# A change to a kernel

A Trainium2 kernel in raw Bass. Each change is traced through the code before it is run; then its result is given, and at the end why.

## The inputs

The reference program's inputs, by name, type and shape:

~~~text
x: float32 [8, 256, 128]
ctx_1024: float32 [8, 64, 128]
mask_BxS2_bk0: bool [8, 64]
L0_xattn_Wq: float32 [128, 128]
L0_xattn_bq: float32 [128]
L0_xattn_Wk: float32 [128, 128]
L0_xattn_bk: float32 [128]
L0_xattn_Wv: float32 [128, 128]
L0_xattn_bv: float32 [128]
L0_xattn_Wo: float32 [128, 128]
L0_xattn_bo: float32 [128]
L0_ffn_gate_w: float32 [128, 8]
L0_ffn_c_fc: float32 [8, 128, 512]
L0_ffn_fc_bias: float32 [8, 1, 512]
L0_ffn_c_proj: float32 [8, 512, 128]
L0_ffn_proj_bias: float32 [8, 1, 128]
L1_xattn_Wq: float32 [1024, 128]
L1_xattn_bq: float32 [1024]
L1_xattn_Wk: float32 [1024, 128]
L1_xattn_bk: float32 [1024]
L1_xattn_Wv: float32 [1024, 128]
L1_xattn_bv: float32 [1024]
L1_xattn_Wo: float32 [128, 1024]
L1_xattn_bo: float32 [128]
L1_ffn_Wq: float32 [128, 128]
L1_ffn_Wk: float32 [128, 128]
L1_ffn_Wv: float32 [128, 128]
L1_ffn_Wo: float32 [128, 128]
L1_ffn_bo: float32 [128]
L1_ffn_Wr: float32 [128, 8]
L1_ffn_We1: float32 [8, 128, 512]
L1_ffn_be1: float32 [8, 512]
L1_ffn_We2: float32 [8, 512, 128]
L1_ffn_be2: float32 [8, 128]
L1_ffn_ln1_g: float32 [128]
L1_ffn_ln1_b: float32 [128]
L1_ffn_ln2_g: float32 [128]
L1_ffn_ln2_b: float32 [128]
L2_xattn_Wq: float32 [128, 128]
L2_xattn_bq: float32 [128]
L2_xattn_Wkv: float32 [128, 256]
L2_xattn_bkv: float32 [256]
L2_xattn_Wout: float32 [128, 128]
L2_xattn_bout: float32 [128]
L2_ffn_gate_w: float32 [8, 128]
L2_ffn_ln_w: float32 [128]
L2_ffn_ln_b: float32 [128]
L2_ffn_fc1s: float32 [8, 512, 128]
L2_ffn_b1s: float32 [8, 512]
L2_ffn_fc2s: float32 [8, 128, 512]
L2_ffn_b2s: float32 [8, 128]
L3_xattn_fm_w: float32 [8, 8]
L3_xattn_fm_b: float32 [8]
L3_xattn_fc_w: float32 [128, 256]
L3_xattn_fc_b: float32 [128]
L3_ffn_weight: float32 [128, 128]
L3_ffn_alpha: float32 [1]
L3_ffn_bias: float32 [128]
~~~

## The kernel

This version passes the check below. Parts that the changes do not touch are left out, as marked.

~~~python
from contextlib import ExitStack
import numpy as np
import concourse.bass as bass
from concourse import mybir
F32 = mybir.dt.float32
F32R = mybir.dt.float32r
I32 = mybir.dt.int32
BF16 = mybir.dt.bfloat16
ALU = mybir.AluOpType
ACT = mybir.ActivationFunctionType
X_AXIS = mybir.AxisListType.X
B, TQ, D = 8, 256, 128
N = B * TQ
NT = N // 128
TK = 64
H, HD = 16, 8
C = H // 2
HD1 = 64
E, F = 8, 512
# ... lines 20 to 22 left out
def wait(eng, sem, value):
    if isinstance(value, int) and value <= 0:
# ... lines 25 to 37 stand in the diff
        self.rows, self.at, self.width, self.first = rows, {}, 0, 0
# ... lines 39 to 42 left out
    def view(self, tensor, name, parts=None):
# ... lines 44 to 65 left out
    cols.first = cols.width
# ... lines 67 to 100 left out
def build(nc, t):
    cols = packs()
    with ExitStack() as ctx:
        def sb(name, shape, dt=F32):
            return ctx.enter_context(nc.sbuf_tensor(name, shape, dt))
        def sem(name):
            return ctx.enter_context(nc.semaphore(name))
        ps = ctx.enter_context(nc.psum_tensor("ps", [128, 8, 512], F32))
        cw = sb("cw", [128, cols.width])
        x = sb("x", [128, NT, D])
        xn = sb("xn", [128, NT, D])
        xnT = sb("xnT", [128, N])
        K = lambda n, parts=None: cols.view(cw, n, parts)
        ident = K("ident")
        ones_row = K("row0_ones")[:, 0:128]
        kT = sb("kT", [128, 2, B * TK])
        big = sb("big", [128, 2 * B * C * 128])
# ... lines 118 to 120 left out
        pT = sb("pT", [128, 2, C, TQ])
# ... lines 122 to 124 left out
        stats = sb("stats", [128, 2, 2, 6])
# ... lines 126 to 128 left out
        in_cw, in_rest, in_x, in_sel = sem("in_cw"), sem("in_rest"), sem("in_x"), sem("in_sel")
        passed, passed_pool = sem("passed"), sem("passed_pool")
        chain, links = sem("dve_chain"), [0]
        def linked(v, ins):
# ... lines 133 to 154 stand in the diff
                self.mT_raw = sem("attn_mT_raw")
                self.mT_done = sem("attn_mT_done")
                self.s_done = sem("attn_s_done")
                self.p_done = sem("attn_p_done")
# ... lines 159 to 165 stand in the diff
                self.y_done = sem("attn_y_done")
        class MoeSignals:
            def __init__(self):
                self.logits = sem("moe_logits")
                self.logits_read = sem("moe_logits_read")
                self.exp_out = sem("moe_exp_out")
                self.chain = chain
                self.picked = sem("moe_picked")
                self.prefix = sem("moe_prefix")
                self.probs_done = sem("moe_probs_done")
        class RowSignals:
            def __init__(self):
# ... lines 178 to 194 left out
        class ChoiceSignals:
            def __init__(self):
# ... lines 197 to 207 left out
        class WideSignals:
            def __init__(self):
# ... lines 210 to 234 left out
                self.y_done = sem("wide_y_done")
        class SelfSignals:
            def __init__(self):
# ... lines 238 to 244 stand in the diff
                self.kblk_done = sem("self_kblk_done")
# ... lines 246 to 251 left out
                self.pv_done = sem("self_pv_done")
# ... lines 253 to 259 stand in the diff
        class TernarySignals:
            def __init__(self):
                self.abs_done = sem("tern_abs_done")
                self.sum_done = sem("tern_sum_done")
                self.w_done = sem("tern_w_done")
                self.o_raw = sem("tern_o_raw")
                self.o_done = sem("tern_o_done")
                self.t_done = sem("tern_t_done")
                self.x_done = sem("tern_x_done")
# ... lines 269 to 275 stand in the diff
        shift = sb("shift", [128, 2, 2])
        class Norm:
            def __init__(self, src, eps, affine=None, keep=None, residual=True, rows=None, transposed=True, shifted=False):
                self.rows = rows
                def batches(kind, used):
                    before = kinds[kind]
# ... lines 282 to 287 left out
            def tile(self, n):
                return self.src[:, bass.ds(n, 1), :].rearrange("p a d -> p (a d)")
            def dve_stats(self, v, b, u):
# ... lines 291 to 300 stand in the diff
                g.wait_ge(aggr_done, 2 * (self.n0 + b) + 2)
                g.sem_inc(passed_pool, 1)
                g.tensor_scalar(rstd[:, u, :], mv[:, u, :, 1], self.eps, None, ALU.add).then_inc(eps_done, 1)
                g.wait_ge(eps_done, self.n0 + b + 1)
                g.tensor_tensor(rstd[:, u, :], rstd[:, u, :], K("minus_half"), ALU.pow).then_inc(rstd_done, 1)
            def pool_shift(self, g, b, u):
                g.wait_ge(rstd_done, self.n0 + b + 1)
# ... lines 308 to 316 left out
            def dve_apply(self, v, b, u):
# ... lines 318 to 332 left out
            def pe_transpose(self, p, b, u, bank):
                p.wait_ge(xn_done, self.n0 + b + 1)
                for k in range(2):
                    ins = p.transpose(bank[:, 128 * k:128 * k + 128], xs[:, u, k, :], ident)
                ins.then_inc(xT_raw, 1)
            def act_xT(self, a, b, u, bank):
                a.wait_ge(xT_raw, self.n0 + b + 1)
                a.activation(xnT[:, bass.ds(b * TQ, TQ)], bank, ACT.Copy).then_inc(ln_xT_done, 1)
# ... lines 341 to 346 stand in the diff
        XT_RAW = ps[:, 1, 256:512]
        keys_r = sb("keys_r", [128, H, TQ], F32R)
        queries_r = sb("queries_r", [128, 2, 2, 4, TQ], F32R)
        kb = keys_r[:, :, :].rearrange("p h k -> p (h k)").rearrange("p (u a h k) -> p u a h k", u=2, a=2, h=H)
        k_split = big[:, 0:4096].rearrange("p (a t n) -> p a t n", a=2, t=4)
        q_raw = big[:, 4096:6144]
        q_upper = big[:, 6144:8192]
# ... lines 354 to 370 stand in the diff
                self.wv = weights[:, 1024:1152]
                self.wo = [weights[:, 1152:1280], weights[:, 1280:1408]]
                self.scale = D ** -0.5 if parts == 2 else HD ** -0.5
                self.bv, self.bo = (K("fmb_row"), K("fcb")) if parts == 2 else (K(f"bv{layer}"), K(f"bo{layer}"))
            def sync_prepare(self, sp):
                for sm, value in self.sync_after:
                    sp.wait_ge(sm, value)
# ... lines 378 to 396 left out
            def act_prepare(self, a):
                s, P = self.s, self.parts
# ... lines 399 to 419 left out
            def dve_prepare(self, v):
                s, P = self.s, self.parts
                v.wait_ge(s.v_zeroing, self.q0 + 1)
                for j in range(2):
                    ins = v.memset(self.v_all[64 * j:64 * j + 64, :, :, self.ones_at + j:self.ones_at + j + 1], 1.0)
# ... lines 425 to 433 stand in the diff
                if P == 1:
                    v.wait_ge(s.v_zero, self.q0 + 1)
                    v.wait_ge(s.v_raw, self.q0 + 1)
# ... lines 437 to 440 left out
            def pool_prepare(self, g):
# ... lines 442 to 452 stand in the diff
                        b = i - 1
                        n = self.n0 + b
                        p.wait_ge(s.q_split, self.m0 + b + 1)
                        p.wait_ge(s.kb_done, self.m0 + P * b + P)
                        wait(p, s.mT_done, n)
                        wait(p, s.on_done, 2 * (self.m0 + b - 1))
                        for k in range(2):
                            if k == 1:
                                wait(p, s.p_done, 2 * n - 1)
                            for t_ in range(4):
                                for part in range(P):
# ... lines 464 to 468 left out
                    for r in range(2):
                        if has(0):
# ... lines 471 to 476 stand in the diff
                            ins.then_inc(s.q_raw, 1)
                        if has(2) and r < P:
# ... lines 479 to 490 stand in the diff
                        p.wait_ge(s.max_done, 2 * n + 2)
                        for k in range(2):
                            ins = p.transpose(MT_RAW[:, 128 * k:128 * k + 128], nmax[:, w, k, :], ident)
                        ins.then_inc(s.mT_raw, 1)
                    if has(2):
                        b = i - 2
                        p.wait_ge(s.acc_out, self.m0 + P * b + P)
                        for k in range(2):
                            for g in range(2 * P):
                                ins = p.transpose(ps[:, (6, 1)[k], 128 * g:128 * g + 128], acc[:, 256 * g + 128 * k:256 * g + 128 * k + 128], ident)
                            ins.then_inc(s.o_done, 1)
                    if has(3):
                        if has(0):
# ... lines 504 to 509 stand in the diff
                                p.wait_ge(s.mT_done, n + 1)
# ... lines 511 to 518 left out
                        if has(2) and g == 0:
                            p.wait_ge(s.on_done, 2 * (self.m0 + b) + 2)
                            if has(0):
                                p.wait_ge(s.raw_done, 2 * (self.m0 + i) + 2)
# ... lines 523 to 528 stand in the diff
                                ins = p.transpose(ps[:, 7, 128 * k:128 * k + 128], on[:, k, g, :], ident)
                            ins.then_inc(s.oT_raw, 1)
                    if has(2):
                        p.wait_ge(s.oT_done, self.m0 + P * b + P)
                        for k in range(2):
                            out = ps[:, 7, 256 + 128 * k:256 + 128 * k + 128]
                            for part in range(P):
# ... lines 536 to 542 stand in the diff
                    w = 1 - u
                    for r in range(2):
                        if has(0):
                            if r == 0:
                                wait(a, s.q_split, self.m0 + i)
                            a.wait_ge(s.q_raw, 2 * (self.m0 + i) + r + 1)
# ... lines 549 to 556 left out
                        if has(2) and r < P:
                            b = i - 2
                            if r == 0:
                                wait(a, s.o_done, 2 * (self.m0 + b))
                            a.wait_ge(s.pv_done, self.m0 + P * b + r + 1)
                            a.activation(acc[:, 512 * r:512 * r + 512], ps[:, 6, :], ACT.Copy).then_inc(s.acc_out, 1)
                    if has(1):
# ... lines 564 to 569 stand in the diff
                        if has(1):
                            a.wait_ge(s.s_done, 2 * n + g + 1)
                            wait(a, s.pv_done, self.m0 + P * (i - 2))
                            a.activation(pT[:, w, 4 * g:4 * g + 4, :].rearrange("p c q -> p (c q)"),
                                         S4[g].rearrange("p a n -> p (a n)"), ACT.Exp, scale=self.scale).then_inc(s.p_done, 1)
                        if has(2) and g < P:
# ... lines 576 to 582 stand in the diff
                    w = 1 - u
                    if has(1):
                        n = self.n0 + i - 1
                        for k in range(2):
# ... lines 587 to 600 stand in the diff
                        for k in range(2):
                            v.wait_ge(s.o_done, 2 * m + k + 1)
# ... lines 603 to 610 stand in the diff
                                    o[:, :, 0:16 * P].rearrange("p c (j s d) -> p c j s d", j=2, s=P)[:, :, :, part, :],
# ... lines 612 to 618 stand in the diff
                    if has(2):
                        v.wait_ge(s.y_done, self.n0 + b + 1)
                        tiles = x[:, bass.ds(2 * b, 2), :]
# ... lines 622 to 628 stand in the diff
                    if has(0):
                        if isinstance(i, int) and i == 0:
                            g.wait_ge(s.k_split, self.q0 + P)
                            g.wait_ge(s.v_done, self.q0 + 1)
                        wait(g, s.s_done, 2 * (self.n0 + i) - 2)
                        for part in range(P):
# ... lines 635 to 648 stand in the diff
        identr_done = sem("identr_done")
        beta_dram = nc.dram_tensor("beta_rows", (B, C, 128), F32).ap()
        parts_dram = nc.dram_tensor("beta_part_rows", (2, B, C * 128), F32).ap()
# ... lines 652 to 677 left out
        rows_dram = nc.dram_tensor("choice_rows", (N, D + E), F32).ap()
        sums_dram = nc.dram_tensor("choice_sums", (N, D), F32).ap()
# ... lines 680 to 682 left out
        class Moe:
            def __init__(self, layer, norm_before):
                self.L, self.before = layer, norm_before
                self.s = moe_signals
                self.r0 = [0, 1, 3][layer]
# ... lines 688 to 761 left out
        class Slot:
            def __init__(self, ap):
                self.all, self.picked = ap, ap[:, 0:PICKED]
                self.first, self.bias1 = ap[:, 0:F], ap[:, F:F + FC]
                self.bias2, self.second = ap[:, F + FC:PICKED], ap[:, PICKED:WIDTH]
        def slots_at(at, n):
            return [Slot(big[:, at + WIDTH * k:at + WIDTH * (k + 1)]) for k in range(n)]
        BLOCKS = [E * CAP0 // 128, 2 * N // 128 + E]
        row_signals = RowSignals()
# ... lines 771 to 777 left out
        class Experts:
            def __init__(self, layer, norm, moe, gelu, dst):
                self.L, self.norm, self.moe, self.gelu, self.dst = layer, norm, moe, gelu, dst
                self.s, self.n = row_signals, BLOCKS[layer]
                self.n0 = sum(BLOCKS[:layer])
                self.slots = slots_at(0, 4) if layer == 0 else slots_at(E * WIDTH, 3)
                self.rows = nc.dram_tensor(f"rows{layer}", (N, D), F32).ap()
                self.results = nc.dram_tensor(f"results{layer}", (128 * self.n, D), F32).ap()
# ... lines 786 to 876 left out
            def pool(self, g):
                s = self.s
                g.wait_ge(s.idx_done, self.L + 1)
                g.wait_ge(s.rows_out, 16 * B * (self.L + 1))
                for b in range(self.n):
                    self.pool_gather(g, b)
# ... lines 883 to 894 left out
            def pe_transpose(self, p, b):
                s = self.s
                slot, count = self.ring(b)
                p.wait_ge(s.row_in[slot], count)
                if b >= 2:
                    p.wait_ge(s.t_done, self.n0 + b - 1)
                p.transpose(ps[:, b % 2, 0:128], tok_x[:, slot, :], ident).then_inc(s.t_raw, 1)
# ... lines 902 to 999 left out
            def __init__(self, norm, inner, moe):
                self.norm, self.inner, self.moe = norm, inner, moe
                self.s, self.r = ChoiceSignals(), row_signals
                self.n0 = sum(BLOCKS)
                self.slots = slots_at(3216, 6)
                self.w0 = [16 * (2 + E)] + [32] * 3 + [0] * 2
# ... lines 1006 to 1155 left out
            def pe_transpose(self, p, e):
                s, u = self.r, e % 2
                p.wait_ge(s.row_in[e % 4], 4 * self.n0 + 32 * (e // 4) + 32)
                if e >= 2:
                    p.wait_ge(s.t_done, self.n0 + e - 1)
                for h in range(2):
                    ins = p.transpose(ps[:, u, 128 * h:128 * h + 128], xg[:, e, h, 0:D], ident)
                ins.then_inc(s.t_raw, 1)
# ... lines 1164 to 1226 left out
            def __init__(self, norm, add_to=None, pe_after=(), act_after=(), dve_after=(), landed=None, more=None, returns=None):
                self.n, self.add_to, self.landed, self.more, self.returns = norm, add_to, landed, more, returns
                self.pe_after, self.act_after, self.dve_after = pe_after, act_after, dve_after
            def pe(self, p):
                for sm, value in self.pe_after:
                    p.wait_ge(sm, value)
                def body(i, u, has):
                    if has(2):
                        wait(p, ln_xT_done, self.n.t0 + i - 2)
                        self.n.pe_transpose(p, i - 2, u, XT_RAW)
                if self.add_to is None:
                    pipelined(p, body, 3)
            def act(self, a):
                for sm, value in self.act_after:
                    a.wait_ge(sm, value)
                def body(i, u, has):
                    if has(2):
                        self.n.act_xT(a, i - 2, u, XT_RAW)
                if self.add_to is None:
                    pipelined(a, body)
# ... lines 1247 to 1277 left out
                def body(i, u, has):
                    if has(0):
                        if self.returns is not None and 2 * i + 4 < NT:
                            self.returns.pool_back(g, 2 * i + 4, 2 * i + 6)
                        self.n.pool_rstd(g, i, u)
# ... lines 1283 to 1291 left out
        keep = on[:, :, :, :].rearrange("p k a d -> p (k a d)")
# ... lines 1293 to 1301 left out
        class Wide:
            def __init__(self, before, ln):
                self.before, self.ln = before, ln
                self.s = WideSignals()
# ... lines 1306 to 1401 left out
                def body(b, u):
                    wait(sp, s.beta_r_done, b - 1)
                    sp.dma_start(beta_in[:, u, :], parts_dram[:, bass.ds(b, 1), :].rearrange("p a n -> p (a n)")).then_inc((s.beta_in0, s.beta_in1)[u], 16)
# ... lines 1405 to 1474 left out
            def dve(self, v):
                s = self.s
                heads = lambda ap: ap.rearrange("p (h k) -> p h k", k=TK)
                def body(t):
# ... lines 1479 to 1495 left out
                    if t >= 5 and t % 2 == 1 and (t - 5) // 2 < B:
                        b = (t - 5) // 2
                        v.wait_ge(s.y_done, 2 * b + 2)
                        tiles = x[:, 2 * b:2 * b + 2, :]
# ... lines 1500 to 1536 left out
        upper = big[:, 5120:6144]
# ... lines 1538 to 1540 left out
        class SelfAttn:
            def __init__(self, before, ln):
                self.before, self.ln = before, ln
                self.s = SelfSignals()
            def rounds(self, body):
                is_in = lambda b: 0 <= b < B
                for i in range(B + 4):
                    body(i, is_in)
            def pe(self, p):
# ... lines 1550 to 1571 left out
                def pv(b, quad):
# ... lines 1573 to 1576 left out
                    half, lower = quad // 2, quad % 2
# ... lines 1578 to 1649 left out
            def act(self, a):
                s = self.s
                def body(i, is_in):
# ... lines 1653 to 1683 left out
                    if is_in(b):
                        a.wait_ge(s.pv_done, 4 * b + 4)
                        wait(a, s.o_done, b)
                        a.activation(self_acc, ps[:, 6, :], ACT.Copy).then_inc(s.acc_out, 1)
                self.rounds(body)
            def dve_split(self, v, b, half, order, out):
                s = self.s
# ... lines 1691 to 1699 stand in the diff
                v.wait_ge(s.o_done, b + 1)
                wait(v, s.oT_raw, b)
# ... lines 1702 to 1709 stand in the diff
                                    ALU.mult).then_inc(s.on_done, 1)
# ... lines 1711 to 1762 left out
        class Ternary:
            def __init__(self, before):
                self.before = before
                self.s = TernarySignals()
# ... lines 1767 to 1795 left out
            def act(self, a):
                s = self.s
                def body(i, u, has):
                    if has(0):
                        a.wait_ge(s.o_raw, i + 1)
                        wait(a, s.t_done, i - 1)
                        a.activation(yT3[:, u, :], ps[:, 2 + u, 0:256], ACT.Identity, bias=K("b3")).then_inc(s.o_done, 1)
                pipelined(a, body)
            def dve(self, v):
                s = self.s
                def body(i, u, has):
                    if has(1):
                        v.wait_ge(s.t_done, i)
                        tiles = x[:, bass.ds(2 * (i - 1), 2), :]
                        v.tensor_tensor(tiles, tiles, ps[:, 4, 0:256].rearrange("p (a d) -> p a d", a=2), ALU.add).then_inc(s.x_done, 1)
                pipelined(v, body)
            def sync(self, sp):
                s = self.s
                for b in range(B):
# ... lines 1815 to 1824 stand in the diff
        nb = NormPhase(ln_b, dve_after=[(row_signals.returned, 2 * NT)])
        ln_c = Norm(x, 1e-5, keep=xn, shifted=True)
        wide = Wide(ln_b, ln_c)
        ln_d = Norm(res, 1e-6, affine=("ln1_g", "ln1_b"), keep=res)
        selfa = SelfAttn(ln_c, ln_d)
        m1 = Moe(1, ln_d)
# ... lines 1831 to 1847 stand in the diff
        @block.sync
        def _(sp):
            a0.sync_prepare(sp)
            sp.dma_start(cw[:, 0:cols.first], t["cols"][:, 0:cols.first]).then_inc(in_cw, 16)
            sp.dma_start(x[:, :, :], t["x"]).then_inc(in_x, 16)
            sp.dma_start(pT[:, 0, 0:4, :].rearrange("p c q -> p (c q)"), t["head_sel"]).then_inc(in_sel, 16)
            sp.dma_start(cw[:, cols.first:cols.width], t["cols"][:, cols.first:cols.width]).then_inc(in_rest, 16)
# ... lines 1855 to 1872 left out
        def _(v):
            v.wait_ge(in_cw, 16)
            v.memset(nmax[:, :, :, :], 0.0)
# ... lines 1876 to 1882 stand in the diff
            m0.top2(v)
            m0.pair_probs(v, 1)
# ... lines 1885 to 1893 left out
            x1.dve_positions(v)
# ... lines 1895 to 1901 stand in the diff
            c2.dve_threshold(v)
# ... lines 1903 to 1909 stand in the diff
        @block.tensor
        def _(p):
# ... lines 1912 to 1918 stand in the diff
            m0.pe_prefix(p)
# ... lines 1920 to 1926 left out
            m1.pe_prefix(p)
# ... lines 1928 to 1941 stand in the diff
        @block.scalar
        def _(a):
            a.wait_ge(in_cw, 16)
            a.activation(identr[:, :], ident, ACT.Copy).then_inc(identr_done, 1)
# ... lines 1946 to 1952 stand in the diff
            x0.act(a)
            wide.act_prepare(a)
# ... lines 1955 to 1957 left out
            m1.act_probs(a)
# ... lines 1959 to 1970 stand in the diff
        def _(g):
# ... lines 1972 to 1978 stand in the diff
            x0.pool_back(g, 0, NT)
# ... lines 1980 to 1982 left out
            x1.pool(g)
# ... lines 1984 to 1996 stand in the diff
    from concourse.bass_utils import run_bass_kernel_spmd as run
# ... lines 1998 to 2014 left out
    for L, w in ((0, "L0_xattn"), (2, "L2_xattn")):
# ... lines 2016 to 2095 left out
~~~

## The check

Each version is built for the chip and then run in the instruction-level simulator with its race detector on. The run must end, and the outputs must be finite and agree with the reference within bounds. A version can fail by a data race, a semaphore race, a deadlock, NaN or inf, wrong values, a read of memory that it has not written, or a refusal by the build. The simulator fills memory that was never written with NaN and refuses most reads of bytes that still belong to an earlier tile.

## Change 1, to the kernel above

~~~diff
--- before.py
+++ after.py
@@ -25,13 +25,7 @@
         return
     eng.wait_ge(sem, value)
 def pipelined(eng, body, lags=2):
-    peeled = lags + lags % 2
-    for i in range(peeled):
-        body(i, i % 2, lambda lag, i=i: 0 <= i - lag < B)
-    with eng.Fori(peeled // 2, B // 2) as pair:
-        body(2 * pair, 0, lambda lag: True)
-        body(2 * pair + 1, 1, lambda lag: True)
-    for i in range(B, B + lags):
+    for i in range(B + lags):
         body(i, i % 2, lambda lag, i=i: 0 <= i - lag < B)
 class Pack:
     def __init__(self, rows):
@@ -133,22 +127,23 @@
             links[0] += 1
             ins.then_inc(chain, 1)
             v.wait_ge(chain, links[0])
+        def marked(ins):
+            links[0] += 1
+            ins.then_inc(chain, 1)
+            return links[0]
         class AttnSignals:
             def __init__(self):
                 self.w_in = sem("attn_w_in")
                 self.k_raw = sem("attn_k_raw")
                 self.k_done = sem("attn_k_done")
-                self.k_upper = sem("attn_k_upper")
                 self.k_split = sem("attn_k_split")
                 self.v_raw = sem("attn_v_raw")
                 self.v_done = sem("attn_v_done")
                 self.v_zeroing = sem("attn_v_zeroing")
                 self.v_zero = sem("attn_v_zero")
-                self.v_now_done = sem("attn_v_now_done")
                 self.kb_done = sem("attn_kb_done")
                 self.q_raw = sem("attn_q_raw")
                 self.raw_done = sem("attn_raw_done")
-                self.q_upper = sem("attn_q_upper")
                 self.q_split = sem("attn_q_split")
                 self.nat_done = sem("attn_nat_done")
                 self.max_done = sem("attn_max_done")
@@ -159,7 +154,6 @@
                 self.pv_done = sem("attn_pv_done")
                 self.acc_out = sem("attn_acc_out")
                 self.o_done = sem("attn_o_done")
-                self.rsum_done = sem("attn_rsum_done")
                 self.on_done = sem("attn_on_done")
                 self.oT_raw = sem("attn_oT_raw")
                 self.oT_done = sem("attn_oT_done")
@@ -238,7 +232,6 @@
                 self.ones = sem("self_ones")
                 self.qk_raw = sem("self_qk_raw")
                 self.raw_done = sem("self_raw_done")
-                self.upper_done = sem("self_upper_done")
                 self.split_done = sem("self_split_done")
                 self.v_raw = sem("self_v_raw")
                 self.v_done = sem("self_v_done")
@@ -253,7 +246,6 @@
                 self.acc_out = sem("self_acc_out")
                 self.o_done = sem("self_o_done")
                 self.on_done = sem("self_on_done")
-                self.rsum_done = sem("self_rsum_done")
                 self.oT_raw = sem("self_oT_raw")
                 self.oT_done = sem("self_oT_done")
                 self.y_done = sem("self_y_done")
@@ -269,7 +261,7 @@
                 self.out_done = sem("tern_out_done")
         attn_signals, moe_signals = AttnSignals(), MoeSignals()
         kinds = {"all": 0, "transposed": 0, "residual": 0, "affine": 0, "kept": 0, "shifted": 0}
-        stats_done, aggr_done, eps_done = sem("ln_stats_done"), sem("ln_aggr_done"), sem("ln_eps_done")
+        aggr_done, eps_done = sem("ln_aggr_done"), sem("ln_eps_done")
         rstd_done, xn_done, xT_raw = sem("ln_rstd_done"), sem("ln_xn_done"), sem("ln_xT_raw")
         ln_xT_done, ln_x_done, ln_saved = sem("ln_xT_done"), sem("ln_x_done"), sem("ln_saved")
         ln_scaled, ln_shift = sem("ln_scaled"), sem("ln_shift")
@@ -291,10 +283,9 @@
                 v.wait_ge(in_x, 16)
                 wait(v, rstd_done, self.n0 + b)
                 v.sem_inc(passed, 1)
+                made = [marked(v.bn_stats(stats[:, u, k, :], self.tile(2 * b + k))) for k in range(2)]
                 for k in range(2):
-                    v.bn_stats(stats[:, u, k, :], self.tile(2 * b + k)).then_inc(stats_done, 1)
-                for k in range(2):
-                    v.wait_ge(stats_done, 2 * (self.n0 + b) + k + 1)
+                    v.wait_ge(chain, made[k])
                     v.sem_inc(passed, 1)
                     v.bn_aggr(mv[:, u, k, :], stats[:, u, k, :]).then_inc(aggr_done, 1)
             def pool_rstd(self, g, b, u):
@@ -341,6 +332,64 @@
             def pool_save(self, g, b, u):
                 g.wait_ge(xn_done, self.n0 + b + 1)
                 g.tensor_copy(self.keep[:, bass.ds(2 * b, 2), :], xs[:, u, :, :]).then_inc(ln_saved, 1)
+        class PreSignals:
+            def __init__(self):
+                self.aggr_done = sem("pre_aggr_done")
+                self.rstd_done = sem("pre_rstd_done")
+                self.xn_done = sem("pre_xn_done")
+                self.xT_raw = sem("pre_xT_raw")
+                self.xT_done = sem("pre_xT_done")
+        pre_signals = PreSignals()
+        pre_stats, pre_mv = sb("pre_stats", [128, 2, 2, 6]), sb("pre_mv", [128, 2, 2, 2])
+        pre_rstd = sb("pre_rstd", [128, 2, 2])
+        pre_xs = kT[:, 0, :].rearrange("p (u k d) -> p u k d", u=2, k=2)
+        PRE_XT = ps[:, 7, 256:512]
+        class PreNorm:
+            def __init__(self, order, after=(), landed=None, more=None):
+                self.n0, self.s, self.after, self.landed, self.more = B * order, pre_signals, after, landed, more
+            def dve_stats(self, v, b):
+                s, u = self.s, b % 2
+                if b == 0:
+                    for sm, value in self.after:
+                        v.wait_ge(sm, value)
+                if self.landed is not None:
+                    sm, value = self.landed[b]
+                    v.wait_ge(sm, value)
+                    v.sem_inc(passed, 1)
+                    tiles = x[:, 2 * b:2 * b + 2, :]
+                    linked(v, v.tensor_tensor(tiles, tiles, self.more[:, 2 * b:2 * b + 2, :], ALU.add))
+                wait(v, s.rstd_done, 2 * (self.n0 + b - 1))
+                v.sem_inc(passed, 1)
+                made = [marked(v.bn_stats(pre_stats[:, u, k, :], x[:, 2 * b + k, :])) for k in range(2)]
+                for k in range(2):
+                    v.wait_ge(chain, made[k])
+                    v.sem_inc(passed, 1)
+                    v.bn_aggr(pre_mv[:, u, k, :], pre_stats[:, u, k, :]).then_inc(s.aggr_done, 1)
+            def pool_rstd(self, g, b):
+                s, u = self.s, b % 2
+                g.wait_ge(s.aggr_done, 2 * (self.n0 + b) + 2)
+                g.sem_inc(passed_pool, 1)
+                g.tensor_scalar(pre_rstd[:, u, :], pre_mv[:, u, :, 1], 1e-5, None, ALU.add).then_inc(s.rstd_done, 1)
+                g.wait_ge(s.rstd_done, 2 * (self.n0 + b) + 1)
+                g.tensor_tensor(pre_rstd[:, u, :], pre_rstd[:, u, :], K("minus_half"), ALU.pow).then_inc(s.rstd_done, 1)
+            def dve_apply(self, v, b):
+                s, u = self.s, b % 2
+                wait(v, s.xT_raw, self.n0 + b - 1)
+                v.wait_ge(s.rstd_done, 2 * (self.n0 + b) + 2)
+                for k in range(2):
+                    ins = v.scalar_tensor_tensor(pre_xs[:, u, k, :], x[:, 2 * b + k, :], pre_mv[:, u, k, 0:1],
+                                                 pre_rstd[:, u, k:k + 1].to_broadcast([128, D]), ALU.subtract, ALU.mult)
+                ins.then_inc(s.xn_done, 1)
+            def pe_transpose(self, p, b):
+                s = self.s
+                p.wait_ge(s.xn_done, self.n0 + b + 1)
+                for k in range(2):
+                    ins = p.transpose(PRE_XT[:, 128 * k:128 * k + 128], pre_xs[:, b % 2, k, :], ident)
+                ins.then_inc(s.xT_raw, 1)
+            def act_xT(self, a, b):
+                s = self.s
+                a.wait_ge(s.xT_raw, self.n0 + b + 1)
+                a.activation(xnT[:, TQ * b:TQ * b + TQ], PRE_XT, ACT.Copy).then_inc(s.xT_done, 1)
         S4 = [ps[:, 2 + 2 * g:4 + 2 * g, :] for g in range(2)]
         Y = ps[:, 1, 0:256]
         MT_RAW = ps[:, 0, 0:256]
@@ -354,17 +403,16 @@
         acc = big[:, 13952:14976]
         weights = big[:, 14976:14976 + 1408]
         class XAttn:
-            def __init__(self, layer, order, before, ln, pe_after=(), sync_after=None, pool_after=()):
+            def __init__(self, layer, order, pre, ln, pe_after=(), sync_after=None, pool_after=()):
                 self.pe_after, self.pool_after = pe_after, pool_after
                 self.sync_after = pe_after if sync_after is None else sync_after
                 parts = 2 if layer == 3 else 1
-                self.L, self.parts, self.before, self.ln = layer, parts, before, ln
+                self.L, self.parts, self.pre, self.ln = layer, parts, pre, ln
                 self.n0 = B * order
                 self.m0, self.q0 = B * order, order
                 self.s = attn_signals
                 self.W, self.CG = 32 * parts, 4 // parts
                 self.v_all = big[:, 8192:8192 + B * C * self.W].rearrange("p (b c n) -> p b c n", b=B, c=C)
-                self.v_now = big[:, 12800:12800 + 2 * C * self.W].rearrange("p (u c n) -> p u c n", u=2, c=C)
                 self.ones_at = 16 * parts
                 self.wq = weights[:, 0:512].rearrange("p (t n) -> p t n", t=4)
                 self.wk = weights[:, 512:1024].rearrange("p (t n) -> p t n", t=4)
@@ -425,9 +473,8 @@
                 ins.then_inc(s.v_zero, 1)
                 for part in range(P):
                     v.wait_ge(s.k_done, self.q0 + part + 1)
-                    v.tensor_scalar(q_upper.bitcast(I32), q_raw.bitcast(I32), -4096, K("split_sign")[:, 1:2].bitcast(I32),
-                                    ALU.bitwise_and, ALU.bitwise_xor).then_inc(s.k_upper, 1)
-                    v.wait_ge(s.k_upper, self.q0 + part + 1)
+                    linked(v, v.tensor_scalar(q_upper.bitcast(I32), q_raw.bitcast(I32), -4096, K("split_sign")[:, 1:2].bitcast(I32),
+                                              ALU.bitwise_and, ALU.bitwise_xor))
                     v.scalar_tensor_tensor(k_split[:, part, :, :].rearrange("p t n -> p (t n)"), q_raw, K("split_all")[:, 1:2], q_upper,
                                            ALU.mult, ALU.add).then_inc(s.k_split, 1)
                     v.wait_ge(s.k_split, self.q0 + part + 1)
@@ -442,11 +489,13 @@
                 for sm, value in self.pool_after:
                     g.wait_ge(sm, value)
                 g.memset(self.v_all, 0.0).then_inc(self.s.v_zeroing, 1)
+            def rounds(self, body):
+                for i in range(-2, B + 3):
+                    body(i, i % 2, lambda lag, i=i: 0 <= i - lag < B)
             def pe(self, p):
                 s, P, CG = self.s, self.parts, self.CG
                 p.wait_ge(s.v_done, self.q0 + 1)
                 p.wait_ge(s.k_split, self.q0 + P)
-                p.wait_ge(ln_xT_done, self.before.t0 + B)
                 def body(i, u, has):
                     w = 1 - u
                     if has(1):
@@ -471,6 +520,7 @@
                             wait(p, s.raw_done, 2 * (self.m0 + i) + r)
                             if r == 0:
                                 wait(p, ln_x_done, self.ln.r0 + i - 2)
+                                p.wait_ge(self.pre.s.xT_done, self.pre.n0 + i + 1)
                             for k in range(2):
                                 ins = p.matmul(ps[:, 7, 256 * k:256 * k + 256], self.wq[:, 2 * r + k, :], xnT[:, bass.ds(i * TQ, TQ)],
                                                start=True, stop=True)
@@ -479,12 +529,11 @@
                             b = i - 2
                             if r == 0:
                                 p.wait_ge(s.p_done, 2 * (self.n0 + b) + 2)
-                                p.wait_ge(s.v_now_done, self.m0 + b + 1)
                                 wait(p, s.on_done, 2 * (self.m0 + b))
                             wait(p, s.acc_out, self.m0 + P * b + r)
                             for c in range(r * 2 * CG, (r + 1) * 2 * CG):
                                 g, rows = c // CG, slice(self.W * (c % CG), self.W * (c % CG) + self.W)
-                                ins = p.matmul(ps[rows, 6, 256 * (g % 2):256 * (g % 2) + 256], self.v_now[:, u, c, :], pT[:, u, c, :],
+                                ins = p.matmul(ps[rows, 6, 256 * (g % 2):256 * (g % 2) + 256], self.v_all[:, b, c, :], pT[:, u, c, :],
                                                start=True, stop=True)
                             ins.then_inc(s.pv_done, 1)
                     if has(1):
@@ -504,6 +553,11 @@
                             p.wait_ge(s.raw_done, 2 * (self.m0 + i) + 2)
                         wait(p, ln_x_done, self.ln.r0 + i - 2)
                         self.ln.pe_transpose(p, i - 3, w, ps[:, 7, 0:256])
+                    if has(-1):
+                        if has(0):
+                            p.wait_ge(s.raw_done, 2 * (self.m0 + i) + 2)
+                        wait(p, ln_x_done, self.ln.r0 + i - 2)
+                        self.pre.pe_transpose(p, i + 1)
                     for g in range(2):
                         if has(1):
                             if g == 0:
@@ -523,6 +577,8 @@
                             wait(p, ln_x_done, self.ln.r0 + b)
                             if has(3):
                                 p.wait_ge(ln_xT_done, self.ln.t0 + i - 2)
+                            if has(-1):
+                                p.wait_ge(self.pre.s.xT_done, self.pre.n0 + i + 2)
                         if has(2) and g < P:
                             wait(p, s.oT_done, self.m0 + P * b + g)
                             for k in range(2):
@@ -536,7 +592,7 @@
                                 p.matmul(out, oT[:, part, 128 * k:128 * k + 128], self.wo[part], start=(part == 0), stop=False)
                             ins = p.matmul(out, ones_row, self.bo, start=False, stop=True)
                         ins.then_inc(s.y_done, 1)
-                pipelined(p, body, 3)
+                self.rounds(body)
             def act(self, a):
                 s, P = self.s, self.parts
                 def body(i, u, has):
@@ -564,6 +620,8 @@
                         n = self.n0 + i - 1
                         a.wait_ge(s.mT_raw, n + 1)
                         a.activation(nmaxT[:, w, :], MT_RAW, ACT.Copy).then_inc(s.mT_done, 1)
+                    if has(-1):
+                        self.pre.act_xT(a, i + 1)
                     if has(3):
                         self.ln.act_xT(a, i - 3, w, ps[:, 7, 0:256])
                     for g in range(2):
@@ -576,7 +634,7 @@
                             wait(a, s.y_done, self.n0 + b)
                             a.wait_ge(s.oT_raw, self.m0 + P * b + g + 1)
                             a.activation(oT[:, g, :], ps[:, 7, 0:256], ACT.Copy).then_inc(s.oT_done, 1)
-                pipelined(a, body, 3)
+                self.rounds(body)
             def dve(self, v):
                 s, P, CG = self.s, self.parts, self.CG
                 def body(i, u, has):
@@ -587,14 +645,16 @@
                             v.wait_ge(s.nat_done, 2 * n + k + 1)
                             v.tensor_reduce(nmax[:, w, k, 0:H], ps[:, 2 * k:2 * k + 2, :].rearrange("p a (h k) -> p (a h) k", k=TK),
                                             X_AXIS, ALU.max, negate=True).then_inc(s.max_done, 1)
+                    if has(-1):
+                        self.pre.dve_apply(v, i + 1)
                     if has(3):
                         self.ln.dve_apply(v, i - 3, w)
                     if has(0):
                         m = self.m0 + i
                         v.wait_ge(s.raw_done, 2 * m + 2)
                         wait(v, s.q_split, m)
-                        v.tensor_scalar(q_upper[:, 0:1024 * P].bitcast(I32), q_raw[:, 0:1024 * P].bitcast(I32), -4096,
-                                        K("split_sign")[:, 0:1].bitcast(I32), ALU.bitwise_and, ALU.bitwise_xor).then_inc(s.q_upper, 1)
+                        upper_made = marked(v.tensor_scalar(q_upper[:, 0:1024 * P].bitcast(I32), q_raw[:, 0:1024 * P].bitcast(I32), -4096,
+                                                            K("split_sign")[:, 0:1].bitcast(I32), ALU.bitwise_and, ALU.bitwise_xor))
                     if has(2):
                         b = i - 2
                         m = self.m0 + b
@@ -603,8 +663,7 @@
                             wait(v, s.oT_raw, self.m0 + P * b)
                             o = ps[:, (6, 1)[k], 0:256 * P].rearrange("p (c n) -> p c n", n=self.W)
                             sums = rsum[:, k, :].rearrange("p (c j) -> p c j", j=2)
-                            v.reciprocal(sums, o[:, :, self.ones_at:self.ones_at + 2]).then_inc(s.rsum_done, 1)
-                            v.wait_ge(s.rsum_done, 2 * m + k + 1)
+                            linked(v, v.reciprocal(sums, o[:, :, self.ones_at:self.ones_at + 2]))
                             for part in range(P):
                                 ins = v.tensor_tensor(
                                     on[:, k, part, :].rearrange("p (c j d) -> p c j d", c=C, j=2),
@@ -612,7 +671,7 @@
                                     sums.unsqueeze(3).to_broadcast([128, C, 2, HD]), ALU.mult)
                             ins.then_inc(s.on_done, 1)
                     if has(0):
-                        v.wait_ge(s.q_upper, self.m0 + i + 1)
+                        v.wait_ge(chain, upper_made)
                         wait(v, s.s_done, 2 * (self.n0 + i - 1))
                         v.scalar_tensor_tensor(queries_r[:, u, 0:P, :, :].rearrange("p a t q -> p (a t q)"), q_raw[:, 0:1024 * P],
                                                K("split_all")[:, 0:1], q_upper[:, 0:1024 * P], ALU.mult, ALU.add).then_inc(s.q_split, 1)
@@ -622,7 +681,9 @@
                         v.tensor_tensor(tiles, tiles, ps[:, 7, 256:512].rearrange("p (a d) -> p a d", a=2), ALU.add).then_inc(ln_x_done, 1)
                         v.wait_ge(ln_x_done, self.ln.r0 + b + 1)
                         self.ln.dve_stats(v, b, u)
-                pipelined(v, body, 3)
+                    if has(-2):
+                        self.pre.dve_stats(v, i + 2)
+                self.rounds(body)
             def pool(self, g):
                 s, P = self.s, self.parts
                 def body(i, u, has):
@@ -635,14 +696,13 @@
                             g.tensor_tensor(kb[:, u, part, :, :].rearrange("p (t h) k -> p t h k", t=4),
                                             k_split[:, part, :, bass.ds(i * TK, TK)].unsqueeze(2).to_broadcast([128, 4, 4, TK]),
                                             K("quad_mask").unsqueeze(1).unsqueeze(3).to_broadcast([128, 4, 4, TK]), ALU.mult).then_inc(s.kb_done, 1)
-                    if has(1):
-                        wait(g, s.pv_done, self.m0 + P * (i - 2))
-                        g.tensor_copy(self.v_now[:, 1 - u, :, :], self.v_all[:, bass.ds(i - 1, 1), :, :].rearrange("p a c n -> p (a c) n")).then_inc(s.v_now_done, 1)
                     if has(2):
                         self.ln.pool_rstd(g, i - 2, u)
+                    if has(-2):
+                        self.pre.pool_rstd(g, i + 2)
                     if has(3) and self.ln.keep is not None:
                         self.ln.pool_save(g, i - 3, 1 - u)
-                pipelined(g, body, 3)
+                self.rounds(body)
         nfmb = sb("nfmb", [128, 1])
         sel_r = sb("sel_r", [128, C, 128], F32R)
         identr = sb("identr", [128, 128], F32R)
@@ -1691,9 +1751,8 @@
                 both = raw[:, 1024 * half:1024 * half + 1024]
                 v.wait_ge(s.raw_done, 4 * b + 2 * half + 2)
                 wait(v, s.split_done, 2 * b + order)
-                v.tensor_scalar(upper.bitcast(I32), both.bitcast(I32), -4096, K("split_sign")[:, half:half + 1].bitcast(I32),
-                                ALU.bitwise_and, ALU.bitwise_xor).then_inc(s.upper_done, 1)
-                v.wait_ge(s.upper_done, 2 * b + order + 1)
+                linked(v, v.tensor_scalar(upper.bitcast(I32), both.bitcast(I32), -4096, K("split_sign")[:, half:half + 1].bitcast(I32),
+                                          ALU.bitwise_and, ALU.bitwise_xor))
                 v.scalar_tensor_tensor(out, both, K("split_all")[:, half:half + 1], upper, ALU.mult, ALU.add).then_inc(s.split_done, 1)
             def dve_normalise(self, v, b):
                 s = self.s
@@ -1702,8 +1761,7 @@
                 for k in range(2):
                     o = ps[:, 6, 256 * k:256 * k + 256].rearrange("p (x n) -> p x n", n=32)
                     sums = rsum[:, k, :].rearrange("p (x t) -> p x t", t=2)
-                    v.reciprocal(sums, o[:, :, 16:18]).then_inc(s.rsum_done, 1)
-                    v.wait_ge(s.rsum_done, 2 * b + k + 1)
+                    linked(v, v.reciprocal(sums, o[:, :, 16:18]))
                     v.tensor_tensor(on[:, k, 0, :].rearrange("p (x t d) -> p x t d", x=8, t=2),
                                     o[:, :, 0:16].rearrange("p x (t d) -> p x t d", t=2),
                                     sums.unsqueeze(3).to_broadcast([128, 8, 2, HD]),
@@ -1815,10 +1873,9 @@
                     sp.wait_ge(s.x_done, b + 1)
                     sp.dma_start(t["out"][:, 2 * b:2 * b + 2, :], x[:, 2 * b:2 * b + 2, :]).then_inc(s.out_done, 16)
                 sp.wait_ge(s.out_done, 16 * B)
-        ln0 = Norm(x, 1e-5, residual=False)
-        first = NormPhase(ln0)
+        pre0 = PreNorm(0, after=[(in_x, 16)])
         ln_a = Norm(x, 1e-5, keep=xn)
-        a0 = XAttn(0, 0, ln0, ln_a)
+        a0 = XAttn(0, 0, pre0, ln_a)
         m0 = Moe(0, ln_a)
         x0 = Experts(0, ln_a, m0, ACT.Gelu, x)
         ln_b = Norm(x, 1e-5, residual=False)
@@ -1831,17 +1888,15 @@
         x1 = Experts(1, ln_d, m1, ACT.Gelu, res)
         ln_e = Norm(res, 1e-6, affine=("ln2_g", "ln2_b"), residual=False, transposed=False)
         ne = NormPhase(ln_e, add_to=x, returns=x1)
-        ln_f = Norm(x, 1e-5, residual=False)
-        nf = NormPhase(ln_f, dve_after=[(xT_raw, ln_e.n0 + B)])
-        a2 = XAttn(2, 1, ln_f, Norm(x, 1e-5, keep=xn), [(row_signals.y_done, sum(BLOCKS))], sync_after=[(wide.s.y_done, 2 * B)],
+        pre2 = PreNorm(1, after=[(xT_raw, ln_e.n0 + B)])
+        a2 = XAttn(2, 1, pre2, Norm(x, 1e-5, keep=xn), [(row_signals.y_done, sum(BLOCKS))], sync_after=[(wide.s.y_done, 2 * B)],
                    pool_after=[(row_signals.fc2_done, sum(BLOCKS))])
         ln_g = Norm(xn, 1e-5, affine=("lnw", "lnb"), residual=False, rows=xn_rows, transposed=False)
         m2 = Moe(2, a2.ln)
         c2 = Choice(a2.ln, ln_g, m2.s)
         ng = NormPhase(ln_g, dve_after=[(ln_saved, a2.ln.k0 + B)])
-        ln_h = Norm(x, 1e-5, residual=False)
-        nh = NormPhase(ln_h, landed=[(c2.s.back[b // 2], 32) for b in range(B)], more=xn)
-        a3 = XAttn(3, 2, ln_h, Norm(x, 1e-5), [(c2.s.biased, E)], sync_after=[(m2.s.logits, 3)],
+        pre3 = PreNorm(2, landed=[(c2.s.back[b // 2], 32) for b in range(B)], more=xn)
+        a3 = XAttn(3, 2, pre3, Norm(x, 1e-5), [(c2.s.biased, E)], sync_after=[(m2.s.logits, 3)],
                    pool_after=[(c2.s.idx_done, 1)])
         fin = Ternary(a3.ln)
         block = ctx.enter_context(nc.Block())
@@ -1876,7 +1931,6 @@
             linked(v, v.tensor_scalar(nfmb[:, 0:1], K("fmb"), -1.0, None, ALU.mult))
             v.wait_ge(in_x, 16)
             a0.dve_prepare(v)
-            first.dve(v)
             a0.dve(v)
             v.wait_ge(in_rest, 16)
             m0.dve_logits(v)
@@ -1895,7 +1949,6 @@
             x1.dve(v)
             ne.dve(v)
             a2.dve_prepare(v)
-            nf.dve(v)
             a2.dve(v)
             m2.probs(v)
             ng.dve(v)
@@ -1903,7 +1956,6 @@
             c2.dve_lists(v)
             c2.dve(v)
             a3.dve_prepare(v)
-            nh.dve(v)
             a3.dve(v)
             fin.dve_prepare(v)
             fin.dve(v)
@@ -1912,7 +1964,6 @@
             p.wait_ge(in_cw, 16)
             a0.pe_prepare(p)
             p.wait_ge(identr_done, 2)
-            first.pe(p)
             a0.pe(p)
             p.wait_ge(in_rest, 16)
             m0.pe_logits(p)
@@ -1928,14 +1979,12 @@
             x1.pe_lists(p)
             x1.pe(p)
             a2.pe_prepare(p)
-            nf.pe(p)
             a2.pe(p)
             m2.pe_logits(p)
             c2.pe_threshold(p)
             c2.pe_lists(p)
             c2.pe(p)
             a3.pe_prepare(p)
-            nh.pe(p)
             a3.pe(p)
             fin.pe_prepare(p)
             fin.pe(p)
@@ -1946,7 +1995,6 @@
             a.wait_ge(in_sel, 16)
             a.activation(sel_r[:, :, :].rearrange("p c n -> p (c n)"), pT[:, 0, 0:4, :].rearrange("p c q -> p (c q)"), ACT.Copy).then_inc(identr_done, 1)
             a0.act_prepare(a)
-            first.act(a)
             a0.act(a)
             a.wait_ge(in_rest, 16)
             m0.act_pair(a, 1)
@@ -1959,12 +2007,10 @@
             m1.act_pair(a, 2)
             x1.act(a)
             a2.act_prepare(a)
-            nf.act(a)
             a2.act(a)
             m2.act_probs(a)
             c2.act(a)
             a3.act_prepare(a)
-            nh.act(a)
             a3.act(a)
             fin.act(a)
         @block.gpsimd
@@ -1972,7 +2018,6 @@
             a0.pool_prepare(g)
             c2.pool_zeros(g)
             g.wait_ge(in_cw, 16)
-            first.pool(g)
             g.wait_ge(c2.s.sums_out, 16)
             a0.pool(g)
             x0.pool(g)
@@ -1984,13 +2029,11 @@
             x1.pool_back(g, 0, 4)
             a2.pool_prepare(g)
             ne.pool(g)
-            nf.pool(g)
             a2.pool(g)
             ng.pool(g)
             c2.pool_base(g)
             c2.pool(g)
             a3.pool_prepare(g)
-            nh.pool(g)
             a3.pool(g)
 def kernel(**inputs):
     import concourse.bacc as bacc
~~~

### Trace

1. Inventory, in diff order.
- `pipelined`: the `Fori` loop goes; plain Python rounds `range(B + lags)`.
- `marked`: increments `chain` and returns the ordinal without waiting.
- Signals dropped: `k_upper`, `v_now_done`, `q_upper`, attn `rsum_done`, `upper_done`, self `rsum_done`, `stats_done` (7).
- `Norm.dve_stats` waits on `chain` through `made`.
- `PreNorm`: five semaphores; `pre_stats`, `pre_mv`, `pre_rstd`; `pre_xs` over `kT[:, 0, :]`; `PRE_XT` = bank 7, columns 256:512; writes `xnT`.
- `XAttn`: `pre` replaces `before`; `v_now` goes; `rounds` runs i = -2..10; the start wait on `ln_xT_done` goes.
- PE, ACT, DVE and Pool bodies gain pre steps at lags -1 and -2; the pv matmul reads `v_all[:, b, c, :]`.
- `dve_split` and `dve_normalise` use `linked`.
- ln0, ln_f, ln_h and their NormPhases go; pre0, pre2, pre3 enter; calls are removed per engine.

2. `pipelined`. With B=8 and lags=3, i runs 0..10 and each lag gets batches 0..7 once. With lags=2 (Ternary), i runs 0..9. The indices are ints, and `bass.ds(int, n)` is already used with the peeled ints. With ints, `2 * i + 4 < NT` holds for i=0..5 and stops at i=6 (16 < 16). Covered.

3. Does `chain` survive non-blocking marks? Only DVE increments it in the printed lines. VectorE is strict FIFO, so increments come in issue order. In `made`, ordinals L+1 and L+2 are waited in turn. `upper_made` may be followed by two `linked` reciprocals before `v.wait_ge(chain, upper_made)`; they only raise the count, after upper's own increment. Python ordinals would be wrong in a hardware loop, but that loop is gone.

4. Semaphores and space. Seven go, five come. The buffers add 96+32+16 = 144 bytes of data per partition; the full total is not printed. `pre_xs` is 2·2·128 = 512 columns, exactly B·TK.

5. `PreNorm` counts, n0=0. stats(b) waits `rstd_done` ≥ 2(b-1): b=0 and b=1 skip, b=2 waits 2 (batch 0 complete), b=7 waits 12 (batch 5). This covers the Pool read of `pre_mv[u]`. Pool makes 2b+1, then 2b+2, and waits for 2b+1 between its two instructions. `dve_apply(b)` waits 2b+2. Does Pool overwrite `pre_rstd[u]` while apply(b-2) reads it? Pool rstd(b) waits `aggr_done` 2b+2; DVE issues that aggregation in round b-2, after apply(b-2) in round b-3, in FIFO. Closed. The slot of `pre_xs` is guarded by `wait(v, s.xT_raw, self.n0 + b - 1)`, so transposes of b-2 are complete.

6. First rounds. i=-2: DVE stats(0), Pool rstd(0). i=-1: DVE apply(0), stats(1); PE transposes 0; ACT copies it, `xT_done`=1. i=0: PE q waits `pre.n0 + i + 1` = 1; DVE applies 1 and does stats(2). i=3: apply(4), transpose 4, stats(5). i=5 is the last stats (7), i=6 the last apply (7), i=7 the last q, waiting `xT_done` 8.

7. Bank 7 between PE and ACT. With `has(3)` and `has(-1)` both true (i=3..6), PE writes the ln transpose to 0:256, then the pre transpose to 256:512. Can ACT read 0:256 while PE writes the other half? That would be a same bank × quadrant collision, an error by the Trainium skill's PSUM page. ACT, however, calls `self.pre.act_xT(a, i + 1)` before `self.ln.act_xT`, and the first waits for the pre transpose. PE then waits `ln_xT_done` and `pre.n0 + i + 2` before the oT transposes. The order holds.

8. Other readers of bank 7. ACT's q copies: PE waits `raw_done` 2(m0+i)+2 before the pre transpose. DVE's read of y(i-3): `ln_x_done` ≥ r0+i-2. ACT's oT copy of i-3: PE already waited `oT_done` before its y matmuls. Next round's q waits `xT_done`. At i=-1, PE has passed the `v_done` and `k_split` waits at the start of `pe`.

9. Cycles. DVE round i: max(i-1), pre apply(i+1), ln apply(i-3), split(i), output(i-2), stats. Pre apply needs Pool round i-1, whose kb wait asks for s of batch i-3, made in PE round i-2. Pool's save follows both rstd steps. PE's pre transpose needs DVE's pre apply, before anything DVE wants from that later PE work. ACT's exp waits come after its xT copies. No cycle appears.

10. `v_now` removed. pv reads `v_all[:, b, c, :]` with b=i-2 an int: [128, W] of the same fp32 view, as before. Its completion is covered by `p.wait_ge(s.v_done, self.q0 + 1)` at PE's start. Pool's `pv_done` wait protected only `v_now`. kb keeps its `s_done` wait.

11. x and `xnT`. Tile b is read by apply in round b-1; its residual is added in round b+2, behind DVE's wait on `y_done`. The landed add is `linked` before the stats. pre2 keeps the `xT_raw` condition and pre3 the `back` condition. ACT writes `xnT` slice i+1 by pre and i-3 by ln; q reads slice i behind `xT_done`. Earlier PE readers precede the PE transpose that releases ACT.

12. Removed start wait `ln_xT_done, before.t0+B`. q now has a per-batch wait, and everything later in the body follows q. Norm counters are assigned at construction, so dropping three norms shifts producers and waiters together in the printed lines. Hidden uses of `before` cannot be checked.

13. `kT` as scratch. Next loads, of `weights` and not of `kT`: a2's `sync_prepare` waits `wide.s.y_done`; a3's waits `m2.s.logits` 3; both lie past the earlier pre transposes. Does `pe_prepare` use kT at all, and if so is it finished before apply(0)? DVE waited all `k_done` values, and for P=1 also `v_raw`. For P=2 no printed DVE wait covers the v projection: `v_raw` stands under `if P == 1`. Whether that projection reads `kT[:, 0]`, and whether it precedes the k matmuls, is in lines left out, so nothing is established against it.

14. `dve_split` and `dve_normalise`: each `linked` waits for its own producer, as the dropped semaphores did. `scalar_tensor_tensor` has all SBUF inputs at partition 0, which closes the quadrant hazard. The transposes are fp32 into one bank.

15. Weighing. No printed line gives a certain fault. The riskiest new accesses are the `PRE_XT` writes in bank 7, closed by the ACT order and the `xT_done` waits, and the `kT` reuse in layer 3, which rests partly on unseen order. The forecast is a pass; a data race on `kT` would be the first alternative.

Verdict before the run: it passes the check (chance of passing: 71 in 100).

### Result

The version passed the check.

## Why change 1 passed

A near version failed with a data race:

~~~text
PsumBankConflict: PSUM bank conflict (core 0): Activation READ(ps) and the earlier PE WRITE(ps) both use PSUM bank 0, partitions 0-31, and nothing orders them: the earlier instruction is PE instruction #44 and engine Activation is only synchronized with PE instructions through #42.
Prior Instruction I-5048 :  PE Matmult out=[dt.float32@ps_set+384:[[4096, 128], [1, 128]]] in=[dt.float32@cw_set:[[5905, 128], [1, 128]], dt.float32@kT_set+128:[[1024, 128], [1, 128]]] start_tensor_calc=True stop_tensor_calc=True is_transpose=True tile_size=(128, 128) tile_position=(0, 0)  update:S[pre_xT_raw]++1
[cut]
~~~

From that version to this one:

~~~diff
--- before.py
+++ after.py
@@ -344,5 +344,5 @@
         pre_rstd = sb("pre_rstd", [128, 2, 2])
         pre_xs = kT[:, 0, :].rearrange("p (u k d) -> p u k d", u=2, k=2)
-        PRE_XT = ps[:, 0, 256:512]
+        PRE_XT = ps[:, 7, 256:512]
         class PreNorm:
             def __init__(self, order, after=(), landed=None, more=None):
@@ -505,5 +505,4 @@
                         p.wait_ge(s.kb_done, self.m0 + P * b + P)
                         wait(p, s.mT_done, n)
-                        p.wait_ge(self.pre.s.xT_done, self.pre.n0 + min(i + 1, B))
                         wait(p, s.on_done, 2 * (self.m0 + b - 1))
                         for k in range(2):
@@ -543,8 +542,4 @@
                             ins = p.transpose(MT_RAW[:, 128 * k:128 * k + 128], nmax[:, w, k, :], ident)
                         ins.then_inc(s.mT_raw, 1)
-                    if has(-1):
-                        if not has(1):
-                            wait(p, self.pre.s.xT_done, self.pre.n0 + i + 1)
-                        self.pre.pe_transpose(p, i + 1)
                     if has(2):
                         b = i - 2
@@ -559,4 +554,9 @@
                         wait(p, ln_x_done, self.ln.r0 + i - 2)
                         self.ln.pe_transpose(p, i - 3, w, ps[:, 7, 0:256])
+                    if has(-1):
+                        if has(0):
+                            p.wait_ge(s.raw_done, 2 * (self.m0 + i) + 2)
+                        wait(p, ln_x_done, self.ln.r0 + i - 2)
+                        self.pre.pe_transpose(p, i + 1)
                     for g in range(2):
                         if has(1):
@@ -578,4 +578,6 @@
                             if has(3):
                                 p.wait_ge(ln_xT_done, self.ln.t0 + i - 2)
+                            if has(-1):
+                                p.wait_ge(self.pre.s.xT_done, self.pre.n0 + i + 2)
                         if has(2) and g < P:
                             wait(p, s.oT_done, self.m0 + P * b + g)
~~~

The easiest place to break is PSUM bank 7. `self.ln.pe_transpose` writes columns 0:256, then `self.pre.pe_transpose` writes 256:512, and ACT reads both. ACT runs `self.pre.act_xT(a, i + 1)` first, which waits for `xT_raw`. PE's later pre transpose is therefore finished before ACT reads either half. PE resumes writing only behind `ln_xT_done` and `self.pre.n0 + i + 2`. Before the pre transpose, `raw_done` closes ACT's q copies and `ln_x_done` closes DVE's read of `ps[:, 7, 256:512]`.

The near version put `PRE_XT` at `ps[:, 0, 256:512]`, beside `MT_RAW`, and transposed right after `ins.then_inc(s.mT_raw, 1)`. The message shows a PE write at `ps_set+384`, the second pre transpose, as PE #44, with ACT synchronized only through #42. Two pre transposes after #42 fit exactly. The ACT instruction is cut; likely it is the `MT_RAW` copy, released by `mT_raw` alone. `kT_set+128` is slot 0, which fits i=1, the first round with both `has(1)` and `has(-1)`.

The rule, from the PSUM skill page and matched by the message, is that two engines need an order per bank and quadrant; disjoint columns do not help. Bank 0 now takes no pre transpose.

The trace in hindsight. The forecast was right. Step 7 decided it: for i=3..6 both transposes share bank 7, and ACT's pre copy comes first. Step 8 closed the q copies, the y read and the oT copy. Recounts agree: seven signals dropped, five added, 144 bytes, `rstd_done` waits of 2 and 12, last stats at i=5. Step 13 rested on left-out lines for the layer 3 v projection and `kT`; step 12 left hidden uses of `before` open, and step 4 the space total. The pass settles these for the build and the simulator only; a run on a chip is not run.

To carry over. When a change puts a new PE output into the free half of a used PSUM bank, check that each other engine's read of the old half waits for the new write or finishes before it. A semaphore raised by the old write alone is not enough.
